# A change to a kernel

A Trainium2 kernel in raw Bass. Each change is traced through the code before it is run; then its result is given, and at the end why.

## The inputs

From the reference program:

~~~python
kernel_name = 'mk_gnn_ffn_d2_gnn_r8_006e86'
~~~

The reference program's inputs, by name, type and shape:

~~~text
x: float32 [1250, 512]
src: int32 [21250]
dst: int32 [21250]
edge_attr_128: float32 [21250, 128]
L0_gnn_Wk: float32 [512, 256]
L0_gnn_bk: float32 [256]
L0_gnn_Wq: float32 [512, 256]
L0_gnn_bq: float32 [256]
L0_gnn_Wv: float32 [512, 256]
L0_gnn_bv: float32 [256]
L0_gnn_Wa: float32 [256, 512]
L0_gnn_ba: float32 [512]
L0_gnn_Wf: float32 [512, 512]
L0_gnn_bf: float32 [512]
L0_ffn_router_w: float32 [64, 512]
L0_ffn_bias: float32 [64]
L0_ffn_shared_w_gate: float32 [2, 256, 512]
L0_ffn_shared_w_up: float32 [2, 256, 512]
L0_ffn_shared_w_down: float32 [2, 512, 256]
L0_ffn_w_gate: float32 [64, 256, 512]
L0_ffn_w_up: float32 [64, 256, 512]
L0_ffn_w_down: float32 [64, 512, 256]
L1_gnn_W1: float32 [512, 640]
L1_gnn_b1: float32 [512]
L1_gnn_W2: float32 [512, 512]
L1_gnn_b2: float32 [512]
L1_gnn_W_ih: float32 [1536, 512]
L1_gnn_W_hh: float32 [1536, 512]
L1_gnn_b_ih: float32 [1536]
L1_gnn_b_hh: float32 [1536]
L1_gnn_gamma: float32 [512]
L1_gnn_beta: float32 [512]
L1_gnn_run_mean: float32 [512]
L1_gnn_run_var: float32 [512]
L1_ffn_grid: float32 [12]
L1_ffn_w1_base: float32 [256, 512]
L1_ffn_w1_spline: float32 [256, 512, 8]
L1_ffn_w2_base: float32 [512, 256]
L1_ffn_w2_spline: float32 [512, 256, 8]
~~~

## The kernel

This version passes the check below. Parts that the changes do not touch are left out, as marked.

~~~python
from contextlib import ExitStack
import concourse.bass as bass
from concourse import mybir
ALU = mybir.AluOpType
ACT = mybir.ActivationFunctionType
AX_X = mybir.AxisListType.X
F32 = mybir.dt.float32
F32R = mybir.dt.float32r
F16 = mybir.dt.float16
I32 = mybir.dt.int32
U32 = mybir.dt.uint32
RMAX = bass.bass_isa.ReduceOp.max
P = 128
N = 1250
D = 512
KD = D // P
NB = 10
B = N // NB
E = 21250
T = E // B
TU = 4
U = -(-T // TU)
W = 125
ED = 128
H, DH = 8, 32
HV = H * DH
NE, TOPK = 64, 6
# ... lines 28 to 35 left out
SPANS = [(0, 512), (512, 512), (1024, N - 1024)]
# ... lines 37 to 46 left out
class Core:
    def __init__(self, nc, ctx):
        self.nc, self.sems, self.loads = nc, [], []
        sb = lambda name, shape, dt: ctx.enter_context(nc.sbuf_tensor(name, shape, dt))
        self.xT = sb("xT", [P, KD, N], F32)
        self.nT = sb("nT", [P, KD, N], F32)
        self.par = sb("par", [P, NPAR], F32)
        self.ident = sb("ident", [P, P], F32)
        self.meanw = sb("meanw", [P, P], F32)
        self.iota16 = sb("iota16", [B, N + W + 1], F16)
        self.zero16 = sb("zero16", [1, 512], F16)
        self.eps = sb("eps", [P, 1], F32)
# ... lines 59 to 68 left out
        self.ps = ctx.enter_context(nc.psum_tensor("ps", [P, 8, 512], F32))
        self.psf = self.ps[:, :, :].rearrange("p b c -> p (b c)")
    def sem(self, name):
        self.sems.append(self.nc.alloc_semaphore(name=name))
        return self.sems[-1]
# ... lines 74 to 77 left out
    def ahead(self, stack, name, shape, source):
        buf = stack.enter_context(self.nc.sbuf_tensor(name, shape, F32))
        self.loads.append((buf, source, self.sem(name + "_in")))
# ... lines 81 to 84 left out
def block_range(c, eng, b):
    lo = eng.value_load(c.tab[0:1, b:b + 1], min_val=0, max_val=U - 1)
    hi = eng.value_load(c.tab[0:1, NB + b:NB + b + 1], min_val=1, max_val=U)
    off = eng.value_load(c.tab[0:1, 2 * NB + b:2 * NB + b + 1], min_val=0, max_val=U * NB + U)
    return lo, hi, off
# ... lines 90 to 92 left out
    before = eng.value_load(c.utab[0:1, 2 * U + u:2 * U + u + 1], min_val=0, max_val=U * NB)
# ... lines 94 to 96 left out
def setup(c, d):
    nc = c.nc
    s_const, s_fill, s_pad = (c.sem("su_" + n) for n in ("const", "fill", "pad"))
    c.s_idx, c.s_x = c.sem("su_idx"), c.sem("su_x")
    with nc.Block() as block:
        @block.sync
        def _(sp):
            sp.dma_start(c.dstI[:, :], d["dst"]).then_inc(c.s_idx, 16)
            sp.wait_ge(s_pad, 1)
            sp.dma_start(c.srcI[:, 0:T], d["src"]).then_inc(c.s_idx, 16)
            sp.dma_start(c.xT[:, :, :], d["xT"]).then_inc(c.s_x, 16)
            sp.dma_start(c.par[:, :], d["par"]).then_inc(c.s_x, 16)
        @block.gpsimd
        def _(pool):
            pool.memset(c.srcI[:, :], 0).then_inc(s_pad, 1)
            pool.memset(c.ident[:, :], 0.0).then_inc(s_fill, 1)
            pool.memset(c.zero16[:, :], 0.0)
            pool.memset(c.meanw[:, :], 1.0 / D)
            pool.memset(c.eps[:, :], 1e-5)
            pool.memset(c.one[:, :], 1.0)
            pool.iota(c.iota16[:, :], pattern=[[1, N + W + 1]], base=0, channel_multiplier=0,
                      allow_small_or_imprecise_dtypes=True)
            pool.wait_ge(s_fill, 1)
            pool.affine_select(out=c.ident[:, :], in_=c.ident[:, :], compare_op=ALU.not_equal, fill=1.0,
                               base=0, pattern=[[-1, P]], channel_multiplier=1).then_inc(s_const, 1)
            pool.wait_ge(s_const, 1)
def unit_ranges(c, room):
    at = [0]
    def cut(parts, *shape):
        size = 1
        for n in shape:
# ... lines 128 to 130 left out
        return t if len(shape) == 1 else t.rearrange("p (a b) -> p a b", a=shape[0])
    both = cut(P, 2, U * TU)
    most = cut(P, 2, U * TU)
    thr = cut(1, NB, U)
    tile_no = cut(1, NB, U)
    hi_u = cut(1, 2, U)
    c1 = cut(1, NB, U)
    c2 = cut(1, NB, U)
    lo, hi, cnt, tabf = cut(1, NB), cut(1, NB), cut(1, NB), cut(1, 3 * NB)
    ublo, ubhi, ucnt, uone, upre = (cut(1, U) for _ in range(5))
    s_both, s_most, s_step, s_iota = (c.sem("ur_" + n) for n in ("both", "most", "step", "iota"))
# ... lines 142 to 145 left out
                  allow_small_or_imprecise_dtypes=True).then_inc(s_iota, 1)
        pool.wait_ge(s_both, 2)
        pool.partition_all_reduce(most[:, :, :], both[:, :, :], P, RMAX).then_inc(s_most, 1)
    def dve_part(dve):
        done = [0]
        def then(ins):
            done[0] += 1
            ins.then_inc(s_step, 1)
            dve.wait_ge(s_step, done[0])
        dve.memset(c.dstF[:, :], -1.0)
        dve.memset(c.srcF[:, :], -1.0)
        dve.memset(c.dstN[:, :], 1.0)
        then(dve.memset(both[:, :, :], -1e6))
        dve.wait_ge(c.s_idx, 32)
        then(dve.tensor_copy(c.dstF[:, 0:T], c.dstI[:, :]))
        dve.tensor_copy(c.srcF[:, 0:T], c.srcI[:, 0:T])
        dve.tensor_scalar(c.dstN[:, 0:T], c.dstF[:, 0:T], -1.0, None, ALU.mult)
        dve.tensor_copy(both[0:B, 0, 0:T], c.dstF[:, 0:T]).then_inc(s_both, 1)
        dve.tensor_scalar(both[0:B, 1, 0:T], c.dstF[:, 0:T], -1.0, None, ALU.mult).then_inc(s_both, 1)
        dve.wait_ge(s_most, 1)
        dve.wait_ge(s_iota, 1)
        then(dve.tensor_reduce(hi_u[:, :, :], most[0:1, :, :].rearrange("p a (u q) -> p a u q", q=TU),
                               AX_X, ALU.max))
        up = hi_u[0:1, 0:1, :].broadcast_to([1, NB, U])
        dn = hi_u[0:1, 1:2, :].broadcast_to([1, NB, U])
        then(dve.tensor_tensor(c1[:, :, :], up, thr[:, :, :], ALU.is_ge))
        then(dve.scalar_tensor_tensor(c2[:, :, :], dn, float(B - 1), thr[:, :, :], ALU.add, ALU.add))
        then(dve.scalar_tensor_tensor(c2[:, :, :], c2[:, :, :], 0.0, c1[:, :, :], ALU.is_ge, ALU.mult))
        then(dve.scalar_tensor_tensor(c1[:, :, :], tile_no[:, :, :], -1000.0, c2[:, :, :],
                                      ALU.add, ALU.mult))
        then(dve.tensor_reduce(lo[:, :], c1[:, :, :], AX_X, ALU.min))
        then(dve.tensor_scalar(lo[:, :], lo[:, :], 1000.0, float(U - 1), ALU.add, ALU.min))
        then(dve.scalar_tensor_tensor(c1[:, :, :], tile_no[:, :, :], 1.0, c2[:, :, :], ALU.add, ALU.mult))
        then(dve.tensor_reduce(hi[:, :], c1[:, :, :], AX_X, ALU.max))
        then(dve.scalar_tensor_tensor(hi[:, :], lo[:, :], 1.0, hi[:, :], ALU.add, ALU.max))
        then(dve.tensor_tensor(cnt[:, :], hi[:, :], lo[:, :], ALU.subtract))
        then(dve.memset(tabf[:, 2 * NB:2 * NB + 1], float(U)))
        for b in range(1, NB):
            a = 2 * NB + b
            then(dve.tensor_tensor(tabf[:, a:a + 1], tabf[:, a - 1:a], cnt[:, b - 1:b], ALU.add))
        then(dve.tensor_tensor(tabf[:, 2 * NB:], tabf[:, 2 * NB:], lo[:, :], ALU.subtract))
        then(dve.tensor_copy(tabf[:, 0:NB], lo[:, :]))
        then(dve.tensor_copy(tabf[:, NB:2 * NB], hi[:, :]))
        then(dve.tensor_copy(c.tab[:, :], tabf[:, :]))
        top, low = hi_u[0:1, 0, :], hi_u[0:1, 1, :]
        then(dve.tensor_scalar(ublo[:, :], low, -1.0, None, ALU.mult))
        then(dve.tensor_tensor(ubhi[:, :], top, ublo[:, :], ALU.subtract))
        reach = ubhi[:, :].rearrange("p (o u) -> p o u", o=1).broadcast_to([1, NB, U])
        then(dve.tensor_tensor(c1[:, :, :], reach, thr[:, :, :], ALU.is_ge))
        then(dve.tensor_reduce(ucnt[:, :], c1[:, :, :].rearrange("p b u -> p u b"), AX_X, ALU.add))
        then(dve.memset(uone[:, :], 1.0))
        then(dve.tensor_tensor_scan(upre[:, :], uone[:, :], ucnt[:, :], 0.0, ALU.mult, ALU.add))
        then(dve.tensor_tensor(upre[:, :], upre[:, :], ucnt[:, :], ALU.subtract))
        dve.tensor_copy(c.utab[:, 0:U], ublo[:, :])
        dve.tensor_copy(c.utab[:, U:2 * U], ucnt[:, :])
        then(dve.tensor_copy(c.utab[:, 2 * U:], upre[:, :]))
# ... lines 202 to 253 stand in the diff
        for k in range(kt):
            mm = pe.matmul(c.psf[:, at + a:at + a + w], weight(k, m), source(k)[:, a:a + w],
                           start=(k == 0), stop=(k == kt - 1))
    return mm
def tile_sum(c, bank, rows=P):
    return c.psf[0:rows, bank * 512:bank * 512 + N]
def attention(c, d):
    nc = c.nc
    with ExitStack() as ctx:
        sb = lambda name, shape, dt: ctx.enter_context(nc.sbuf_tensor(name, shape, dt))
        acc = sb("acc", [P, KD, N], F32)
        aggT, den = acc[:, 0:2, :], acc[:, 2:4, :]
        mid = ctx.enter_context(ExitStack())
        sm = lambda name, shape, dt: mid.enter_context(nc.sbuf_tensor(name, shape, dt))
        vs = sm("vs", [B, NB, H, 2 * DH], F32)
        count = sm("count", [B, NB, N], F32)
        by_head = lambda t: t.rearrange("p (h d) -> p h d", d=DH)
        all_k = lambda t, w: t.rearrange("p (o n) -> p o n", o=1).broadcast_to([P, KD, w])
        PIECES = [("qk", i, j) for i in range(len(SPANS)) for j in range(4)] + [("v", b, 0) for b in range(NB)]
        QK = 4 * len(SPANS)
        sizes = (8, 2, 2, 2, 2, 2, 1, 1, 1, 1)
        GROUPS = [range(sum(sizes[:b]), sum(sizes[:b + 1])) for b in range(NB)]
        FIRST, ROT, HL = 3, 5, 4
        bank = lambda r: FIRST + r % ROT
        with ExitStack() as cx:
            sf = lambda name, shape, dt: cx.enter_context(nc.sbuf_tensor(name, shape, dt))
            wqkv = sf("wqkv", [P, 3, KD, HV], F32)
            rstd = sf("rstd0", [P, N], F32)
            hl = sf("qkhl", [P, HL, 2, 512], F32R)
            dst1 = sf("dst1", [B, TU, B], F16)
            src1 = sf("src1", [B, TU, N], F16)
            s_wqkv, s_mean, s_cent, s_sq, s_var, s_std, s_rstd, s_norm, s_mm, s_hi, s_ev, s_tab, s_hot, s_free, \
                s_full, s_out = (c.sem("fr_" + n) for n in ("wqkv", "mean", "cent", "sq", "var", "std", "rstd", "norm",
                                                            "mm", "hi", "ev", "tab", "hot", "free", "full", "out"))
            s_st = [c.sem(f"fr_st{i}") for i in range(HL)]
            pool_ranges, dve_ranges = unit_ranges(c, acc[:, :, :].rearrange("p k n -> p (k n)"))
            mean, var = c.psf[:, 0:N], c.psf[:, 1536:1536 + N]
            block = cx.enter_context(nc.Block())
            @block.gpsimd
            def _(pool):
                pool_ranges(pool)
                pool.memset(vs[:, :, :, DH:], 1.0)
            @block.sync
            def _(sp):
                sp.dma_start(wqkv[:, :, :, :], d["wqkv"]).then_inc(s_wqkv, 16)
                for r in range(QK):
                    _, i, j = PIECES[r]
                    a, w = SPANS[i]
                    sp.wait_ge(s_ev, r + 1)
                    for part in range(2):
                        sp.dma_start(d["qk"][j // 2, part, j % 2 * P:j % 2 * P + P, a:a + w],
                                     hl[:, r % HL, part, 0:w].bitcast(F32)).then_inc(s_st[r % HL], 16)
                for i in range(HL):
                    sp.wait_ge(s_st[i], 32 * len(range(i, QK, HL)))
            @block.tensor
            def _(pe):
                pe.sem_inc(s_free, 2 + 2 * U)
                def piece(r):
# ... lines 312 to 314 left out
                    if kind == "qk":
                        a, w = SPANS[i]
                        pe.wait_ge(s_norm, i + 1)
                        for k in range(KD):
                            mm = pe.matmul(c.ps[:, bank(r), 0:w], wqkv[:, j // 2, k, j % 2 * P:j % 2 * P + P],
                                           c.nT[:, k, a:a + w], start=(k == 0), stop=(k == KD - 1))
                    else:
                        for k in range(KD):
                            mm = pe.matmul(c.ps[0:B, bank(r), 0:HV], c.nT[:, k, i * B:i * B + B], wqkv[:, 2, k, :],
# ... lines 324 to 326 left out
                for a, w in SPANS:
                    for k in range(KD):
                        mm = pe.matmul(mean[:, a:a + w], c.meanw[:, :], c.xT[:, k, a:a + w],
                                       start=(k == 0), stop=(k == KD - 1))
                    mm.then_inc(s_mean, 1)
                for i, (a, w) in enumerate(SPANS):
                    pe.wait_ge(s_sq, i + 1)
                    for k in range(KD):
                        mm = pe.matmul(var[:, a:a + w], c.meanw[:, :], acc[:, k, a:a + w],
                                       start=(k == 0), stop=(k == KD - 1))
                    mm.then_inc(s_var, 1)
                pe.wait_ge(s_wqkv, 16)
                pe.wait_ge(s_std, len(SPANS))
                for b in range(NB):
# ... lines 341 to 346 left out
                    lo, hi, off = block_range(c, pe, b)
                    for a, w in SPANS:
                        pe.matmul(c.psf[0:B, a:a + w], c.zero16[0:1, 0:B], c.zero16[0:1, 0:w],
                                  start=True, stop=False, skip_group_check=True)
                    with pe.Fori(lo, hi) as u:
                        for h in range(TU // 2):
                            pe.wait_ge(s_hot, (u + off) * 2 + h + 1)
                            for q in (2 * h, 2 * h + 1):
                                for a, w in SPANS:
                                    mm = pe.matmul(c.psf[0:B, a:a + w], dst1[:, q, :],
                                                   src1[:, q, a:a + w], start=False, stop=False,
                                                   skip_group_check=True)
                            mm.then_inc(s_free, 1)
                    for a, w in SPANS:
                        mm = pe.matmul(c.psf[0:B, a:a + w], c.zero16[0:1, 0:B], c.zero16[0:1, 0:w],
                                       start=False, stop=True, skip_group_check=True)
                    mm.then_inc(s_full, 1)
            @block.scalar
            def _(act):
                def high(r):
                    kind, i, j = PIECES[r]
                    if kind == "qk":
                        w = SPANS[i][1]
# ... lines 370 to 372 left out
                        act.activation(hl[:, r % HL, 0, 0:w], c.ps[:, bank(r), 0:w], ACT.Identity,
                                       bias=c.p("bq" if j < 2 else "bk", j % 2)).then_inc(s_hi, 1)
                for i, (a, w) in enumerate(SPANS):
                    act.wait_ge(s_cent, i + 1)
                    act.activation(acc[:, :, a:a + w], c.nT[:, :, a:a + w], ACT.Square).then_inc(s_sq, 1)
                for i, (a, w) in enumerate(SPANS):
                    act.wait_ge(s_var, i + 1)
                    act.activation(rstd[:, a:a + w], var[:, a:a + w], ACT.Sqrt, bias=c.eps[:, 0:1])\
                        .then_inc(s_std, 1)
# ... lines 382 to 388 left out
            def _(dve):
# ... lines 390 to 392 left out
                def evict(r):
                    kind, i, j = PIECES[r]
                    if kind == "qk":
                        w = SPANS[i][1]
                        dve.wait_ge(s_hi, r + 1)
                        dve.scalar_tensor_tensor(hl[:, r % HL, 1, 0:w], c.ps[:, bank(r), 0:w],
# ... lines 399 to 401 left out
                    else:
                        dve.wait_ge(s_mm, r + 1)
                        dve.tensor_tensor(vs[:, i, :, 0:DH], by_head(c.ps[0:B, bank(r), 0:HV]),
                                          by_head(c.p("bv", rows=B)), ALU.add).then_inc(s_ev, 1)
                for i, (a, w) in enumerate(SPANS):
                    dve.wait_ge(s_mean, i + 1)
                    dve.tensor_tensor(c.nT[:, :, a:a + w], c.xT[:, :, a:a + w], all_k(mean[:, a:a + w], w),
                                      ALU.subtract).then_inc(s_cent, 1)
                for i, (a, w) in enumerate(SPANS):
                    dve.wait_ge(s_std, i + 1)
                    dve.reciprocal(rstd[:, a:a + w], rstd[:, a:a + w]).then_inc(s_rstd, 1)
                    dve.wait_ge(s_rstd, i + 1)
                    dve.tensor_tensor(c.nT[:, :, a:a + w], c.nT[:, :, a:a + w], all_k(rstd[:, a:a + w], w), ALU.mult)\
                        .then_inc(s_norm, 1)
                for r in GROUPS[0]:
                    evict(r)
                for b in range(NB):
                    lo, hi, off = block_range(c, dve, b)
# ... lines 420 to 437 left out
        s_sc, s_ex, s_wt, s_av, s_raw, s_res = (c.sem("at_" + n) for n in ("sc", "ex", "wt", "av", "raw", "res"))
        s_stk = [c.sem(f"at_stk{i}") for i in range(4)]
        s_out = [c.sem(f"at_out{i}") for i in range(2)]
        scale = DH ** -0.5
# ... lines 442 to 450 left out
        with nc.Block() as block:
            @block.gpsimd
            def _(pool):
                for k in range(KD):
                    pool.tensor_tensor(c.xT[:, k, :], c.xT[:, k, :], c.nT[:, k, :], ALU.add).then_inc(s_res, 1)
            @block.sync
            def _(sp):
                def stack(head):
                    y = head % 4
                    for g in range(P // DH):
                        for to, which, part in ((qs, 0, g // 2), (ks, 1, g % 2)):
                            sp.dma_start(to[g * DH:g * DH + DH, y, :].bitcast(F32),
                                         d["qk"][which, part, head * DH:head * DH + DH, :]).then_inc(s_stk[y], 16)
# ... lines 464 to 482 left out
            def _(pe):
# ... lines 484 to 502 left out
                def values(t):
# ... lines 504 to 507 left out
                    for a, w in SPANS:
                        for y in range(2):
                            mm = pe.matmul(c.psf[y * 2 * DH:y * 2 * DH + 2 * DH, a:a + w], vs[:, b, 2 * pair + y, :],
                                           pair_weights(t)[:, y, a:a + w], start=(b == 0), stop=(b == NB - 1),
                                           skip_group_check=True)
# ... lines 513 to 520 left out
            def _(act):
                def take(pair):
# ... lines 523 to 525 left out
                    act.activation(raw[:, pair % 2, :], c.psf[:, 0:N], ACT.Copy).then_inc(s_raw, 1)
                for t in range(STEPS):
# ... lines 528 to 531 left out
                    for i, part in enumerate(PARTS):
                        act.wait_ge(s_sc, 3 * t + i + 1)
                        at, to = pair_scores(part), pair_weights(t)
                        if part == "rests":
                            ins = act.activation(to[:, :, MAIN:], at.rearrange("p (y n) -> p y n", y=2), ACT.Exp,
                                                 scale=scale)
# ... lines 538 to 544 left out
            def _(dve):
                for t in range(STEPS):
                    for y in range(2):
                        dve.wait_ge(s_ex, 3 * t + y + 2)
                        to = pair_weights(t)[:, y, :]
                        dve.tensor_tensor(to, to, count[:, t % NB, :], ALU.mult)\
                            .then_inc(s_wt, 1)
# ... lines 552 to 555 left out
        s_w, s_d, s_r, s_m1, s_m2, s_a1, s_a2 = (
            c.sem("ao_" + n) for n in ("w", "d", "r", "m1", "m2", "a1", "a2"))
        with nc.Block() as block:
            @block.sync
            def _(sp):
                sp.dma_start(waf[:, :, :], d["waf"]).then_inc(s_w, 16)
            @block.tensor
            def _(pe):
                pe.wait_ge(s_w, 16)
                for i, (a, w) in enumerate(SPANS):
                    for bank, first, kt, source, ready, full in ((0, 0, 2, aggT, 2 * (i + 1), s_m1),
                                                                 (KD, 2, KD, o1, KD * (i + 1), s_m2)):
                        pe.wait_ge(s_r if bank == 0 else s_a1, ready)
                        for m in range(KD):
                            if i and bank:
                                pe.wait_ge(s_a2, KD * (i - 1) + m + 1)
                            for k in range(kt):
                                mm = pe.matmul(c.ps[:, bank + m, 0:w], waf[:, first + k, m * P:m * P + P],
                                               source[:, k, a:a + w], start=(k == 0), stop=(k == kt - 1))
                            mm.then_inc(full, 1)
            @block.vector
            def _(dve):
                for i, (a, w) in enumerate(SPANS):
                    for k in range(2):
                        n, dn, ag = 2 * i + k, den[:, k, a:a + w], aggT[:, k, a:a + w]
                        dve.scalar_tensor_tensor(dn, dn, 0.0, dn, ALU.is_equal, ALU.add).then_inc(s_d, 1)
                        dve.wait_ge(s_d, 2 * n + 1)
                        dve.reciprocal(dn, dn).then_inc(s_d, 1)
                        dve.wait_ge(s_d, 2 * n + 2)
                        dve.scalar_tensor_tensor(ag, ag, 0.0, dn, ALU.max, ALU.mult).then_inc(s_r, 1)
                for i, (a, w) in enumerate(SPANS):
                    dve.wait_ge(s_a2, KD * (i + 1))
                    dve.tensor_tensor(c.xT[:, :, a:a + w], c.xT[:, :, a:a + w], o2[:, :, a:a + w], ALU.add)
            @block.scalar
            def _(act):
                for i, (a, w) in enumerate(SPANS):
                    for bank, to, bias, full, done in ((0, o1, "ba", s_m1, s_a1), (KD, o2, "bf", s_m2, s_a2)):
                        for m in range(KD):
                            act.wait_ge(full, KD * i + m + 1)
                            act.activation(to[:, m, a:a + w], c.ps[:, bank + m, 0:w], ACT.Relu, bias=c.p(bias, m))\
                                .then_inc(done, 1)
def routing(c, d, wexp, s_rgu, s_rdn, ahead):
    nc = c.nc
    with ExitStack() as ctx:
        sb = lambda name, shape, dt: ctx.enter_context(nc.sbuf_tensor(name, shape, dt))
# ... lines 601 to 621 left out
        before = sb("before", [B, B], F16)
        ones16 = sb("ones16", [B, B], F16)
        zero = sb("zero", [P, 2 * D], F32)
        s_lg, s_t, s_te, s_gu, s_sg, s_h, s_rank, s_dn, s_x, s_ex0, s_ex, s_mask, s_step, s_entry, \
            s_const, s_zero, s_init, s_scat, s_fill = (c.sem("ro_" + n) for n in (
                "lg", "t", "te", "gu", "sg", "h", "rank", "dn", "x", "ex0", "ex", "mask", "step",
                "entry", "const", "zero", "init", "scat", "fill"))
        s_rs = [c.sem(f"ro_rs{i}") for i in range(RS)]
        with nc.Block() as block:
            @block.sync
            def _(sp):
                sp.wait_ge(s_zero, 1)
                sp.dma_start(d["slots"].rearrange("(p r) t -> p (r t)", p=P), zero[:, 0:(CH + 1) * 2])\
                    .then_inc(s_init, 16)
                sp.dma_start(d["yrows"][DUMP:DUMP + 1, :], zero[0:1, 0:D]).then_inc(s_init, 16)
                for b in range(NB):
                    sp.wait_ge(s_te, b + 1)
                    sp.dma_start(d["nrows"][b * B:b * B + B, :], rows[:, b % RS, :]).then_inc(s_rs[b % RS], 16)
                for q in range(2):
                    sp.dma_start(wexp[:, q, 0:WGU], d["wexp"][q, :, 0:WGU]).then_inc(s_rgu[q], 16)
                    sp.dma_start(wexp[:, q, WGU:], d["wexp"][q, :, WGU:]).then_inc(s_rdn[q], 16)
                for i in range(RS):
                    sp.wait_ge(s_rs[i], 16 * len(range(i, NB, RS)))
                sp.wait_ge(s_init, 32)
            @block.gpsimd
            def _(pool):
                pool.memset(zero[:, :], 0.0).then_inc(s_zero, 1)
                pool.memset(ones16[:, :], 1.0).then_inc(s_fill, 1)
                pool.iota(ecol[:, :, :], pattern=[[0, NB], [2, NE]], base=0, channel_multiplier=0,
                          allow_small_or_imprecise_dtypes=True)
                pool.iota(tok[:, :], pattern=[[B, NB]], base=0, channel_multiplier=1,
                          allow_small_or_imprecise_dtypes=True)
                pool.wait_ge(s_fill, 1)
                pool.affine_select(out=before[:, :], in_=ones16[:, :], compare_op=ALU.is_gt, fill=0.0,
                                   base=0, pattern=[[1, B]], channel_multiplier=-1).then_inc(s_const, 1)
                pool.wait_ge(s_init, 32)
                for b in range(NB):
                    pool.wait_ge(s_entry, b + 1)
                    for k in range(TOPK):
                        pool.indirect_dma_start(
                            d["slots"], bass.IndirectOffsetOnAxis(ap=c.kidx[:, b, k:k + 1], axis=0),
                            entry[:, b, k, :], None, bounds_check=DUMP - 1, oob_is_err=False).then_inc(s_scat, 16)
                pool.wait_ge(s_scat, 16 * NB * TOPK)
# ... lines 665 to 712 left out
            def _(act):
                act.wait_ge(s_ex0, 1)
                act.activation(ex[:, :, :], ex[:, :, :], ACT.Exp).then_inc(s_ex, 1)
                for b in range(NB):
                    act.wait_ge(s_t, b + 1)
                    if b >= RS:
                        act.wait_ge(s_rs[b % RS], 16 * (b // RS))
                    act.activation(rows[:, b % RS, :], c.ps[0:B, b % 2, :], ACT.Copy).then_inc(s_te, 1)
                for m in range(FS // P):
                    act.wait_ge(s_gu, 2 * m + 1)
                    if m >= 2:
                        act.wait_ge(s_h, m - 1)
                    act.activation(sg[:, m % 2, :], tile_sum(c, 0), ACT.Silu).then_inc(s_sg, 1)
            @block.vector
            def _(dve):
# ... lines 728 to 739 left out
                dve.tensor_tensor(ex[:, :, :], ex[:, :, :], spread(mx[:, :]), ALU.subtract).then_inc(s_ex0, 1)
# ... lines 741 to 757 left out
                def hidden(m):
                    dve.wait_ge(s_gu, 2 * m + 2)
                    dve.wait_ge(s_sg, m + 1)
                    dve.tensor_tensor(hs[:, m, :], sg[:, m % 2, :], tile_sum(c, 3), ALU.mult).then_inc(s_h, 1)
# ... lines 762 to 783 left out
                for m in range(KD):
                    dve.wait_ge(s_dn, m + 1)
                    dve.scalar_tensor_tensor(c.xT[:, m, :], tile_sum(c, m % 2 * 3), 1.0 / SH, c.xT[:, m, :],
                                             ALU.mult, ALU.add).then_inc(s_x, 1)
def experts(c, d, wexp, s_rgu, s_rdn):
    nc = c.nc
    NQ = 4
    with ExitStack() as ctx:
        sb = lambda name, shape, dt: ctx.enter_context(nc.sbuf_tensor(name, shape, dt))
# ... lines 793 to 803 left out
        s_tab, s_idx, s_idn, s_go, s_t, s_xh, s_xl, s_gu, s_sg, s_he, s_hh, s_hl, s_dn, s_y = (
            c.sem("ex_" + n) for n in ("tab", "idx", "idn", "go", "t", "xh", "xl", "gu", "sg", "he", "hh", "hl",
                                       "dn", "y"))
        s_ghi, s_glo, s_dhi, s_dlo = (c.sem("ex_" + n) for n in ("ghi", "glo", "dhi", "dlo"))
        s_g = [c.sem(f"ex_g{i}") for i in range(2)]
        s_st = [c.sem(f"ex_st{i}") for i in range(NQ)]
        ydst = d["yrows"][0:DUMP, :].rearrange("(p e) f -> p e f", p=CH)
        GU, DN = slice(0, WGU), slice(WGU, WEXP)
        with nc.Block() as block:
# ... lines 813 to 839 left out
            def _(pool):
                pool.wait_ge(s_idx, 1)
                with pool.Fori(0, NE // 2) as i:
                    for q in range(2):
                        pool.wait_ge(s_t, i * 2 + q + 1)
                        pool.tensor_copy(idn[:, q, :], idx[:, bass.ds(i * 4 + 2 * q, 2)]).then_inc(s_idn, 1)
                        pool.wait_ge(s_idn, i * 2 + q + 1)
                        pool.sem_inc(s_go, 1)
                        for h in range(2):
                            pool.indirect_dma_start(
                                xg[:, q, h, :], None, d["nrows"],
                                bass.IndirectOffsetOnAxis(ap=idn[:, q, h:h + 1], axis=0)).then_inc(s_g[q], 16)
# ... lines 852 to 911 left out
            def _(act):
                act.wait_ge(s_idx, 2)
                def weights(e, q, part, raw, size, used, to):
# ... lines 915 to 918 left out
                    act.activation(wh[:, s, part], wexp[:, s, part], ACT.Copy).then_inc(to, 1)
# ... lines 920 to 930 left out
                def silu(e, q):
# ... lines 932 to 935 left out
                    act.activation(sg[:, s, :], c.ps[:, 2 + 2 * s, 0:2 * CAP], ACT.Silu).then_inc(s_sg, 1)
# ... lines 937 to 977 left out
            def _(dve):
# ... lines 979 to 990 left out
                def columns(e, q):
# ... lines 992 to 994 left out
                    dve.tensor_tensor(two(xl[:, s, :, :]), c.ps[:, 0:2, 0:2 * CAP], two(xh[:, s, :, :]).bitcast(F32),
                                      ALU.subtract).then_inc(s_xl, 1)
# ... lines 997 to 1031 left out
    PS = 4
    with ExitStack() as ctx:
        part = ctx.enter_context(nc.sbuf_tensor("part", [B, PS, TOPK, D], F32))
        s_p = [c.sem(f"co_p{i}") for i in range(PS)]
        s_sum, s_x = c.sem("co_sum"), c.sem("co_x")
        with nc.Block() as block:
            @block.gpsimd
            def _(pool):
                for b in range(NB):
                    if b >= PS:
                        pool.wait_ge(s_sum, b - PS + 1)
                    for k in range(TOPK):
                        pool.indirect_dma_start(
                            part[:, b % PS, k, :], None, d["yrows"],
                            bass.IndirectOffsetOnAxis(ap=c.kidx[:, b, k:k + 1], axis=0)).then_inc(s_p[b % PS], 16)
            @block.tensor
            def _(pe):
                for b in range(NB):
                    pe.wait_ge(s_p[b % PS], 16 * TOPK * (b // PS + 1))
                    if b >= 2:
                        pe.wait_ge(s_x, b - 1)
                    for m in range(KD):
                        for k in range(TOPK):
                            mm = pe.matmul(c.ps[:, b % 2, m * B:m * B + B], part[:, b % PS, k, m * P:m * P + P],
                                           c.ident[0:B, 0:B], start=(k == 0), stop=(k == TOPK - 1))
                    mm.then_inc(s_sum, 1)
            @block.vector
            def _(dve):
                for b in range(NB):
                    dve.wait_ge(s_sum, b + 1)
                    to = c.xT[:, :, b * B:b * B + B]
                    dve.tensor_tensor(to, to, c.ps[:, b % 2, 0:KD * B].rearrange("p (m n) -> p m n", n=B),
                                      ALU.add).then_inc(s_x, 1)
def feed_forward(c, d):
    nc = c.nc
    with ExitStack() as ctx:
        c.kidx = ctx.enter_context(nc.sbuf_tensor("kidx", [B, NB, TOPK], U32))
        s_rgu, s_rdn = ([c.sem(f"ex_{n}{q}") for q in range(2)] for n in ("rgu", "rdn"))
# ... lines 1070 to 1077 left out
def edge_network(c, d):
    nc = c.nc
    with ExitStack() as ctx:
        sb = lambda name, shape, dt: ctx.enter_context(nc.sbuf_tensor(name, shape, dt))
# ... lines 1082 to 1085 left out
        s_mm, s_add = (c.sem("ed_" + n) for n in ("mm", "add"))
        s_rs = [c.sem(f"ed_rs{i}") for i in range(2)]
        with nc.Block() as block:
            @block.sync
            def _(sp):
                for b in range(NB):
                    sp.wait_ge(s_add, b + 1)
                    sp.dma_start(d["prows"][b * B:b * B + B, :], rows[:, b % 2, :]).then_inc(s_rs[b % 2], 16)
                for i in range(2):
                    sp.wait_ge(s_rs[i], 16 * NB // 2)
            @block.tensor
            def _(pe):
                pe.wait_ge(s_w1a, 16)
                pe.wait_ge(s_w1b, 16)
                for b in range(NB):
                    if b >= 2:
                        pe.wait_ge(s_add, b - 1)
                    for k in range(KD):
                        mm = pe.matmul(c.ps[0:B, b % 2, :], c.nT[:, k, b * B:b * B + B], w1a[:, k, :],
                                       start=(k == 0), stop=(k == KD - 1))
                    mm.then_inc(s_mm, 1)
            @block.vector
            def _(dve):
                spline_constants(c, dve)
                for b in range(NB):
                    dve.wait_ge(s_mm, b + 1)
                    if b >= 2:
                        dve.wait_ge(s_rs[b % 2], 16 * (b // 2))
                    dve.tensor_tensor(rows[:, b % 2, :], c.ps[0:B, b % 2, :], c.p("b1", rows=B), ALU.add)\
                        .then_inc(s_add, 1)
# ... lines 1116 to 1123 left out
        s_edge, s_pre, s_msg, s_dist, s_hot, s_seg, s_add, s_zero, s_wh, s_wl, s_ah, s_al = (
            c.sem("eg_" + n) for n in ("edge", "pre", "msg", "dist", "hot", "seg", "add", "zero", "wh", "wl", "ah", "al"))
        s_a = [c.sem(f"eg_a{i}") for i in range(2)]
        s_g = [c.sem(f"eg_g{i}") for i in range(4)]
# ... lines 1128 to 1131 left out
        with nc.Block() as block:
            @block.sync
            def _(sp):
                for u in range(U):
                    if u >= 2:
                        sp.wait_ge(s_al, u - 1)
                    w = len(tiles_of(u)) * B
                    sp.dma_start(attr[:, u % 2, 0:w], d["attr"][:, u * TU * B:u * TU * B + w]).then_inc(s_a[u % 2], 16)
            @block.gpsimd
            def _(pool):
                pool.memset(c.ST[:, :, :], 0.0).then_inc(s_zero, 1)
                for t in range(T):
                    p = t // 2
                    if t % 2 == 0 and p >= 4:
                        pool.wait_ge(s_pre, p - 3)
                    pool.indirect_dma_start(
                        pg[:, p % 4, t % 2, :], None, d["prows"],
                        bass.IndirectOffsetOnAxis(ap=c.srcI[:, t:t + 1], axis=0)).then_inc(s_g[p % 4], 16)
# ... lines 1150 to 1183 left out
            def _(dve):
                dve.sem_inc(s_add, 1)
                def split(u):
# ... lines 1187 to 1190 left out
                    dve.tensor_tensor(al[:, u % 2, 0:w], attr[:, u % 2, 0:w], ah[:, u % 2, 0:w].bitcast(F32),
                                      ALU.subtract).then_inc(s_al, 1)
# ... lines 1193 to 1200 left out
                def add(u):
                    base, count, n = unit_windows(c, dve, u)
                    with dve.Fori(0, count) as k:
# ... lines 1204 to 1206 left out
                        dve.tensor_tensor(to, to, c.ps[:, ACC, 0:KD * W].rearrange("p (m n) -> p m n", n=W),
                                          ALU.add).then_inc(s_add, 1)
                dve.wait_ge(s_wh, 1)
                dve.tensor_tensor(wl[:, :], w1b[:, :], wh[:, :].bitcast(F32), ALU.subtract).then_inc(s_wl, 1)
# ... lines 1211 to 1222 left out
            def _(act):
# ... lines 1224 to 1233 left out
                for u in range(U):
# ... lines 1235 to 1242 left out
                    with act.Fori(0, count) as k:
                        act.wait_ge(s_hot, n + k + 1)
                        at = window(c, base, k)
                        for q in range(m):
                            ins = act.activation(dist[:, q, :], c.iota16[:, at], ACT.Square,
                                                 bias=c.dstN[:, u * TU + q:u * TU + q + 1])
# ... lines 1249 to 1251 left out
                        act.activation(hot[:, 0:m, :], dist[:, 0:m, :], ACT.Relu, scale=-1.0,
                                       bias=c.one[0:B, 0:1]).then_inc(s_hot, 1)
def cell(c, d, w2, s_w2):
    nc = c.nc
    with ExitStack() as ctx:
        sb = lambda name, shape, dt: ctx.enter_context(nc.sbuf_tensor(name, shape, dt))
# ... lines 1258 to 1270 left out
        s_whh, s_wih, s_ones, s_diag, s_db, s_dbe, s_mm, s_a, s_free, s_step, s_std, s_r, s_n, s_tn, s_t, s_u, \
            s_x, s_bs = (c.sem("ce_" + n) for n in ("whh", "wih", "ones", "diag", "db", "dbe", "mm", "a", "free",
                                                    "step", "std", "r", "n", "tn", "t", "u", "x", "bs"))
        with nc.Block() as block:
            @block.sync
            def _(sp):
                sp.dma_start(whh[:, :, :], d["whh"]).then_inc(s_whh, 16)
                sp.dma_start(wih[:, :, :], d["wih"]).then_inc(s_wih, 16)
            @block.gpsimd
            def _(pool):
                pool.memset(ones[:, :], 1.0).then_inc(s_ones, 1)
# ... lines 1282 to 1318 left out
            def _(act):
                act.activation(sc[:, :], c.p("var"), ACT.Sqrt, bias=c.eps[:, 0:1]).then_inc(s_std, 1)
                act.wait_ge(s_bs, 1)
                for m in range(KD):
# ... lines 1323 to 1331 left out
                    act.activation(rr[:, :], tile_sum(c, 3), ACT.Sigmoid, bias=bs[:, m:m + 1]).then_inc(s_free, 1)
# ... lines 1333 to 1338 left out
                    act.activation(zz[:, m % 2, :], zz[:, m % 2, :], ACT.Identity, scale=sc[:, m:m + 1],
                                   bias=sh[:, m:m + 1]).then_inc(s_u, 1)
            @block.vector
            def _(dve):
# ... lines 1343 to 1347 left out
                for b in range(NB):
# ... lines 1349 to 1352 left out
                    if b >= 1:
                        dve.wait_ge(s_db, b)
                        dve.tensor_copy(degb[:, (b - 1) * B:b * B], c.ps[:, 6 + (b - 1) % 2, 0:B]).then_inc(s_dbe, 1)
                dve.wait_ge(s_db, NB)
                dve.tensor_copy(degb[:, (NB - 1) * B:], c.ps[:, 6 + (NB - 1) % 2, 0:B]).then_inc(s_dbe, 1)
                dve.wait_ge(s_std, 1)
                then(dve.reciprocal(sc[:, :], sc[:, :]))
                then(dve.tensor_tensor(sc[:, :], sc[:, :], c.p("gamma"), ALU.mult))
                then(dve.tensor_tensor(sh[:, :], sc[:, :], c.p("mean"), ALU.mult))
                then(dve.tensor_tensor(sh[:, :], c.p("beta"), sh[:, :], ALU.subtract))
                dve.tensor_tensor(bs[:, :], c.p("bih")[:, 0:8], c.p("bhh")[:, 0:8], ALU.add).then_inc(s_bs, 1)
                dve.wait_ge(s_dbe, NB)
                for m in range(KD):
                    dve.wait_ge(s_mm, m + 1)
                    dve.scalar_tensor_tensor(aT[:, m, :], degb[:, :], c.p("b2", m), tile_sum(c, m % 2 * 3),
                                             ALU.mult, ALU.add).then_inc(s_a, 1)
                for m in range(KD):
# ... lines 1370 to 1372 left out
                    dve.tensor_tensor(v, v, rr[:, :], ALU.mult).then_inc(s_r, 1)
# ... lines 1374 to 1381 left out
                    dve.tensor_tensor(zz[:, m % 2, :], tt[:, :], v, ALU.add).then_inc(s_t, 1)
                    then(dve.tensor_tensor(c.xT[:, m, :], c.xT[:, m, :], c.nT[:, m, :], ALU.add))
                    dve.wait_ge(s_u, m + 1)
                    dve.tensor_tensor(c.xT[:, m, :], c.xT[:, m, :], zz[:, m % 2, :], ALU.add).then_inc(s_x, 1)
# ... lines 1386 to 1392 left out
def spline_constants(c, dve):
    s_step, done = c.sem("kc_step"), [0]
# ... lines 1395 to 1419 left out
def spline_network(c, d):
    nc = c.nc
    with ExitStack() as ctx:
        sb = lambda name, shape, dt: ctx.enter_context(nc.sbuf_tensor(name, shape, dt))
# ... lines 1424 to 1426 left out
        XW, WIDE = KD * B, (KD + KH) * B
# ... lines 1428 to 1432 left out
        sq, ra, rb, lf, rt = (sb("k" + n, [P, 2, WIDE], F32) for n in ("sq", "ra", "rb", "lf", "rt"))
        ft = sb("ft", [P, RF, WIDE], F32)
        src = sb("ksrc", [P, 2, WIDE], F32)
        s_ws1, s_ws1o, s_ws2, s_x, s_sq, s_cube, s_r, s_lf, s_rt, s_ft, s_si, s_mm, s_sum, s_h, s_o = (
            c.sem("kn_" + n) for n in ("ws1", "ws1o", "ws2", "x", "sq", "cube", "r", "lf", "rt", "ft", "si", "mm",
# ... lines 1438 to 1444 left out
        def passes(eng, one, end=NB):
# ... lines 1446 to 1452 left out
        def scale(eng, w, i):
            return eng.tensor_scalar(w[:, :, 1 + i, :], w[:, :, 1 + i, :], kcol(C0, i), None, ALU.mult)
        with nc.Block() as block:
            @block.gpsimd
            def _(pool):
                def inputs(t, y):
                    if not fixed(t) or t >= 2:
                        pool.wait_ge(s_cube, (t - 1) * NKNOT + 2)
                        pool.wait_ge(s_si, t - 1)
                    chunk = slice(t * B, t * B + B) if fixed(t) else bass.ds(t * B, B)
                    pool.tensor_copy(src[:, y, 0:XW].rearrange("p (k n) -> p k n", n=B), c.nT[:, :, chunk])\
                        .then_inc(s_x, 1)
                inputs(0, 0)
                pool.wait_ge(s_w2, 16)
                for i in range(NBAS):
                    scale(pool, w2, i).then_inc(s_ws2, 1)
                def one(t, y):
                    if not fixed(t) or t + 1 < NB:
                        inputs(t + 1, 1 - y)
                passes(pool, one, NB - 2)
            @block.vector
            def _(dve):
# ... lines 1475 to 1478 left out
                for i in range(0, NBAS, 2):
                    scale(dve, w1, i).then_inc(s_ws1, 1)
                def output(t, y):
                    dve.wait_ge(s_sum, t + 1)
                    to = c.xT[:, :, (t - 2) * B:(t - 1) * B] if fixed(t) else c.xT[:, :, bass.ds((t - 2) * B, B)]
                    dve.tensor_tensor(to, to, c.ps[:, 2 + y, 0:KD * B].rearrange("p (m n) -> p m n", n=B),
                                      ALU.add).then_inc(s_o, 1)
                def one(t, y):
# ... lines 1487 to 1492 left out
                    def cubes(j):
                        dve.wait_ge(s_sq, t * NKNOT + j + 1)
                        dve.scalar_tensor_tensor(cube[:, j % RT, cs], x, kcol(NEG, j), sq[:, j % 2, cs],
                                                 ALU.add, ALU.mult).then_inc(s_cube, 1)
                    for j in range(4):
                        cubes(j)
                    for i in range(NBAS):
# ... lines 1500 to 1502 left out
                        dve.scalar_tensor_tensor(lf[:, r, cs], cube[:, i % RT, cs], 0.0, ra[:, r, cs],
                                                 ALU.max, ALU.subtract).then_inc(s_lf, 1)
                        dve.wait_ge(s_r, m * 2 + 2)
                        dve.wait_ge(s_cube, t * NKNOT + i + 5 + 2)
                        dve.scalar_tensor_tensor(rt[:, r, cs], cube[:, (i + 4) % RT, cs], 0.0, rb[:, r, cs],
                                                 ALU.min, ALU.add).then_inc(s_rt, 1)
# ... lines 1509 to 1511 left out
                        dve.scalar_tensor_tensor(ft[:, (1 + i) % RF, cs], rt[:, r, cs], kcol(KAP, i), lf[:, r, cs],
                                                 ALU.mult, ALU.max).then_inc(s_ft, 1)
# ... lines 1514 to 1518 left out
            def _(act):
# ... lines 1520 to 1523 left out
                def one(t, y):
# ... lines 1525 to 1530 left out
                    def square(j):
                        act.wait_ge(s_cube, t * NKNOT + j + 1)
                        act.activation(sq[:, j % 2, cs], x, ACT.Square, bias=kcol(NEG, j)).then_inc(s_sq, 1)
# ... lines 1534 to 1552 left out
            def _(pe):
                pe.sem_inc(s_mm, RF)
                def one(t, y):
# ... lines 1556 to 1566 left out
                    for f in range(NF):
# ... lines 1568 to 1571 left out
                        for w, K, first, M, out in layers:
# ... lines 1573 to 1577 left out
                            for m in range(M):
                                for k in range(K):
                                    a = (first + k) * B
                                    mm = pe.matmul(out[:, m * B:m * B + B], w[:, k, f, m * P:m * P + P],
                                                   ft[:, f % RF, a:a + B], start=False, stop=False,
                                                   skip_group_check=True)
# ... lines 1584 to 1589 left out
def finish(c, d):
    s_out = c.sem("out")
    with c.nc.Block() as block:
        @block.sync
        def _(sp):
            sp.dma_start(d["out"], c.xT[:, :, :]).then_inc(s_out, 16)
            sp.wait_ge(s_out, 16)
# ... lines 1597 to 1608 left out
    a["xT"] = tile(v["x"].T)
# ... lines 1610 to 1648 left out
    for name, shape in (("slots", ((CH + 1) * P, 2)), ("nrows", (N, D)), ("yrows", (DUMP + 1, D)), ("prows", (N, D)),
                        ("qk", (2, 2, HV, N))):
# ... lines 1651 to 1655 left out
~~~

## The check

Each version is built for the chip and then run in the instruction-level simulator with its race detector on. The run must end, and the outputs must be finite and agree with the reference within bounds. A version can fail by a data race, a semaphore race, a deadlock, NaN or inf, wrong values, a read of memory that it has not written, or a refusal by the build. The simulator fills memory that was never written with NaN and refuses most reads of bytes that still belong to an earlier tile.

## Change 1, to the kernel above

~~~diff
--- before.py
+++ after.py
@@ -202,52 +202,111 @@
     return pool_part, dve_part
 def layernorm(c, name):
     nc = c.nc
+    LW, PER = 2 * B, 2
+    LS = N // LW
     with ExitStack() as ctx:
-        sq = ctx.enter_context(nc.sbuf_tensor(name + "sq", [P, KD, N], F32))
-        rstd = ctx.enter_context(nc.sbuf_tensor(name + "rstd", [P, N], F32))
-        s_mean, s_cent, s_sq, s_var, s_std, s_rstd = (
-            c.sem(name + n) for n in ("mean", "cent", "sq", "var", "std", "rstd"))
-        mean, var = c.psf[:, 0:N], c.psf[:, 1536:1536 + N]
-        all_k = lambda t, w: t.rearrange("p (o n) -> p o n", o=1).broadcast_to([P, KD, w])
+        sb = lambda n, shape: ctx.enter_context(nc.sbuf_tensor(name + n, shape, F32))
+        sq = sb("sq", [P, KD, N])
+        part = sb("part", [P, 2, N])
+        rstd = sb("rstd", [B, NB])
+        s_p1, s_p2, s_px, s_mean, s_cent, s_sq, s_var, s_std, s_rstd, s_wide = (
+            c.sem(name + n) for n in ("p1", "p2", "px", "mean", "cent", "sq", "var", "std", "rstd", "wide"))
+        mean, wide = c.psf[:, 0:N], c.psf[:, 2048:2048 + N]
+        var = c.ps[0:B, 3, 0:NB]
+        all_k = lambda t: t.rearrange("p (o n) -> p o n", o=1).broadcast_to([P, KD, LW])
+        span = lambda i: slice(i * LW, i * LW + LW)
         loads, c.loads = c.loads, []
+        def pieces(i):
+            a, end = i * LW, i * LW + LW
+            cut = end // 512 * 512
+            return [(a, cut), (cut, end)] if a < cut < end else [(a, end)]
         with nc.Block() as block:
             @block.sync
             def _(sp):
                 for buf, source, s in loads:
                     sp.dma_start(buf[(slice(None),) * len(buf.shape)], source).then_inc(s, 16)
+            @block.gpsimd
+            def _(pool):
+                for i in range(LS):
+                    w = span(i)
+                    pool.tensor_tensor(part[:, 0, w], c.xT[:, 0, w], c.xT[:, 1, w], ALU.add).then_inc(s_p1, 1)
+                    pool.tensor_tensor(part[:, 1, w], c.xT[:, 2, w], c.xT[:, 3, w], ALU.add).then_inc(s_p2, 1)
+                    pool.wait_ge(s_p1, i + 1)
+                    pool.wait_ge(s_p2, i + 1)
+                    pool.tensor_tensor(part[:, 0, w], part[:, 0, w], part[:, 1, w], ALU.add).then_inc(s_px, 1)
             @block.tensor
             def _(pe):
-                for a, w in SPANS:
-                    for k in range(KD):
-                        mm = pe.matmul(mean[:, a:a + w], c.meanw[:, :], c.xT[:, k, a:a + w],
-                                       start=(k == 0), stop=(k == KD - 1))
+                def average(i):
+                    pe.wait_ge(s_px, i + 1)
+                    for a, end in pieces(i):
+                        mm = pe.matmul(mean[:, a:end], c.meanw[:, :], part[:, 0, a:end], start=True, stop=True,
+                                       skip_group_check=True)
                     mm.then_inc(s_mean, 1)
-                for i, (a, w) in enumerate(SPANS):
+                def variance(i):
                     pe.wait_ge(s_sq, i + 1)
-                    for k in range(KD):
-                        mm = pe.matmul(var[:, a:a + w], c.meanw[:, :], sq[:, k, a:a + w],
-                                       start=(k == 0), stop=(k == KD - 1))
+                    for b in range(i * PER, i * PER + PER):
+                        for k in range(KD):
+                            mm = pe.matmul(var[:, b:b + 1], sq[:, k, b * B:b * B + B], c.meanw[:, 0:1],
+                                           start=(k == 0), stop=(k == KD - 1), skip_group_check=True)
                     mm.then_inc(s_var, 1)
+                def widen(i):
+                    pe.wait_ge(s_rstd, i + 1)
+                    for a, end in pieces(i):
+                        for b in range(i * PER, i * PER + PER):
+                            lo, hi = max(a, b * B), min(end, b * B + B)
+                            if lo < hi:
+                                mm = pe.matmul(wide[:, lo:hi], rstd[:, b:b + 1].broadcast_to([B, P]),
+                                               c.ident[0:B, lo - b * B:hi - b * B], start=True, stop=True,
+                                               skip_group_check=True)
+                    mm.then_inc(s_wide, 1)
+                average(0)
+                average(1)
+                for i in range(LS):
+                    variance(i)
+                    if i + 2 < LS:
+                        average(i + 2)
+                    if i:
+                        widen(i - 1)
+                widen(LS - 1)
             @block.vector
             def _(dve):
-                for i, (a, w) in enumerate(SPANS):
+                def center(i):
+                    w = span(i)
                     dve.wait_ge(s_mean, i + 1)
-                    dve.tensor_tensor(c.nT[:, :, a:a + w], c.xT[:, :, a:a + w], all_k(mean[:, a:a + w], w),
-                                      ALU.subtract).then_inc(s_cent, 1)
-                for i, (a, w) in enumerate(SPANS):
+                    dve.tensor_tensor(c.nT[:, :, w], c.xT[:, :, w], all_k(mean[:, w]), ALU.subtract).then_inc(s_cent, 1)
+                def invert(i):
                     dve.wait_ge(s_std, i + 1)
-                    dve.reciprocal(rstd[:, a:a + w], rstd[:, a:a + w]).then_inc(s_rstd, 1)
-                    dve.wait_ge(s_rstd, i + 1)
-                    dve.tensor_tensor(c.nT[:, :, a:a + w], c.nT[:, :, a:a + w], all_k(rstd[:, a:a + w], w), ALU.mult)
+                    cols = rstd[:, i * PER:i * PER + PER]
+                    dve.reciprocal(cols, cols).then_inc(s_rstd, 1)
+                def scale(i):
+                    w = span(i)
+                    dve.wait_ge(s_wide, i + 1)
+                    dve.wait_ge(s_cent, i + 1)
+                    dve.tensor_tensor(c.nT[:, :, w], c.nT[:, :, w], all_k(wide[:, w]), ALU.mult)
+                center(0)
+                center(1)
+                for i in range(LS):
+                    invert(i)
+                    if i + 2 < LS:
+                        center(i + 2)
+                    if i:
+                        scale(i - 1)
+                scale(LS - 1)
             @block.scalar
             def _(act):
-                for i, (a, w) in enumerate(SPANS):
+                def square(i):
+                    w = span(i)
                     act.wait_ge(s_cent, i + 1)
-                    act.activation(sq[:, :, a:a + w], c.nT[:, :, a:a + w], ACT.Square).then_inc(s_sq, 1)
-                for i, (a, w) in enumerate(SPANS):
+                    act.activation(sq[:, :, w], c.nT[:, :, w], ACT.Square).then_inc(s_sq, 1)
+                def root(i):
                     act.wait_ge(s_var, i + 1)
-                    act.activation(rstd[:, a:a + w], var[:, a:a + w], ACT.Sqrt, bias=c.eps[:, 0:1])\
-                        .then_inc(s_std, 1)
+                    act.activation(rstd[:, i * PER:i * PER + PER], var[:, i * PER:i * PER + PER], ACT.Sqrt,
+                                   bias=c.eps[0:B, 0:1]).then_inc(s_std, 1)
+                square(0)
+                for i in range(LS):
+                    if i + 1 < LS:
+                        square(i + 1)
+                    root(i)
 def linear(c, pe, weight, source, m, kt, bank):
     at = bank * 512
     for a, w in SPANS:
~~~

### Trace

1. The diff is one hunk, which rewrites `layernorm`:
- Constants and buffers: `LW` = 250, `PER` = 2, `LS` = 5. `part` [128, 2, 1250] is new, and `rstd` shrinks to [125, 10]. The semaphores `s_p1`, `s_p2`, `s_px` and `s_wide` are new.
- PSUM: `mean` is `psf[:, 0:1250]` (banks 0 to 2), `var` is `ps[0:125, 3, 0:10]` (bank 3), `wide` is `psf[:, 2048:3298]` (banks 4 to 6).
- GpSimd: adds the four k-slices of `c.xT` into `part[:, 0, w]`.
- PE: `average`, `variance`, `widen`, interleaved.
- DVE: `center`, `invert`, `scale`, interleaved.
- ACT: `square`, `root`, interleaved.

2. Pieces and banks. `pieces(0)`: end 250, cut 0, one piece (0, 250). `pieces(1)`: end 500, cut 0, one piece (250, 500). `pieces(2)`: end 750, cut 512, pieces (500, 512) and (512, 750). `pieces(3)`: end 1000, cut 512, below a = 750, so one piece (750, 1000). `pieces(4)`: end 1250, cut 1024, pieces (1000, 1024) and (1024, 1250). No matmul output crosses a bank. Spans 0, 1 and the start of 2 share bank 0 of `mean`; the rest of 2, span 3 and the start of 4 share bank 1. Offset 2048 is the start of bank 4, so `wide` has the same pattern in banks 4 to 6. The old spans of 512 each had a bank of their own.

3. Space. `part` adds 10000 bytes per partition, `rstd` drops from 5000 to 40. The other live buffers are left out, so no total can be formed.

4. Operands. GpSimd touches only `part` and `c.xT`, both SBUF. `variance` takes `sq[:, k, b*B:b*B+B]` [128, 125] as stationary and `c.meanw[:, 0:1]` as moving, giving [125, 1], which fits `var[:, b:b + 1]`. `widen` takes a [125, 128] broadcast as stationary and `c.ident[0:B, ...]` as moving, both from partition 0, giving 128 partitions. Whether a zero step on the stationary operand is accepted, the Trainium skill does not say; this stays open. `center` and `scale` each have one PSUM input.

5. GpSimd order. The third add reads both halves after `pool.wait_ge(s_p1, i + 1)` and `pool.wait_ge(s_p2, i + 1)`. Each trip writes its own columns. `average(i)` reads after `pe.wait_ge(s_px, i + 1)`. `part` is written before it is read on all five trips.

6. Values. `meanw` holds 1/512, so `average` sums 128 partitions of a four-way sum and gives the mean. `variance` gives the mean of squares per token in column b. `widen` gives out[m, n] = rstd[n, b], the token's factor on all partitions. For span 2: piece (500, 512) takes b = 4 with ident columns 0:12; piece (512, 750) takes b = 4 with lo 512, hi 625, columns 12:125, then b = 5 with columns 0:125. Each `start=True` clears the bits of its bank but not the data, and each `var` group of four matmuls closes before the next opens. The arithmetic holds.

7. Deadlock? PE order: average 0, average 1, variance 0, average 2, variance 1, average 3, widen 0, variance 2, average 4, widen 1, variance 3, widen 2, variance 4, widen 3, widen 4. DVE order: center 0, center 1, invert 0, center 2, invert 1, center 3, scale 0, invert 2, center 4, scale 1, invert 3, scale 2, invert 4, scale 3, scale 4. ACT order: square 0, square 1, root 0, square 2, root 1, and so on to root 4.
First trips: variance 0 needs square 0, which needs center 0, which needs average 0. Invert 0 needs root 0, behind square 1, which needs center 1, earlier on DVE. Root 1 is behind square 2, which needs center 2, ahead of invert 1. Middle: invert 2 needs root 2, behind square 3 (center 3, earlier) and variance 2, behind widen 0 (invert 0, earlier). Last: invert 4 needs variance 4, behind widen 2 (invert 2). Every semaphore has one incrementing engine and reaches 5. No cycle forms.

8. Bank 0 of `mean`: is the PE write of span 1 ordered against the DVE read of span 0? The PE lines are `average(0)` then `average(1)`. The only wait in `average(1)` is `pe.wait_ge(s_px, 2)`, raised by GpSimd. It writes `mean[:, 250:500]`, bank 0, all 128 partitions. `center(0)` waits on `dve.wait_ge(s_mean, 1)` only and reads `mean[:, 0:250]`, bank 0, the same quadrants. PE first waits on something downstream of center 0 in `variance(0)` (`s_sq` >= 1), which comes after `average(1)`. DVE first waits for `s_mean` >= 2 in `center(1)`, after its read. Neither access precedes the other by any semaphore. The Trainium skill, "PSUM — Partial Sum Buffer", states that two engines on one bank and quadrant at once collide even on disjoint columns, that the hardware does not arbitrate, and that PSUM is to be guarded by bank rather than address. This pair is an unguarded bank conflict, on the first trip.

9. Does it repeat? `average(2)` writes `mean[:, 500:512]` in bank 0 behind `variance(0)`, which implies center 0 only; center 1 reads bank 0 columns 250:500 unordered against it. `average(3)` writes bank 1 knowing only center 1, while center 2 reads 512:750 there. `average(4)` writes 1000:1024 in bank 1 knowing only center 2, against center 3.

10. Bank 3. `root(0)` reads `var[:, 0:2]` after `s_var` >= 1. `variance(1)` writes `var[:, 2:4]` after `s_sq` >= 2, which comes from square 1, issued ahead of root 0 on ACT. Nothing orders root 0 against that write: a PE and ACT conflict in bank 3.

11. Banks 4 to 6. `widen(1)` writes bank 4 columns 250:500 after `s_rstd` >= 2, from invert 1, which stands ahead of `scale(0)` on DVE. `scale(0)` reads bank 4 columns 0:250. Unordered again.

12. SBUF hazards. `scale(i)` overwrites `c.nT[:, :, w]`: `s_cent` >= i + 1 covers center i, and `s_wide` >= i + 1 follows from widen i, invert i, root i, variance i and `s_sq` >= i + 1, which covers the read by square i. `invert` waits on `s_std`, `widen` on `s_rstd`. The removed `dve.wait_ge(s_rstd, i + 1)` is replaced by that chain. These close.

13. Weighing. Values, written-before-read and progress all close. The zero-step stationary operand is an open chance of a refusal, with no rule against it. The missing order between PE writes and DVE or ACT reads in shared banks is present on every schedule and on several trips. The first such pair is `average(1)` against `center(0)` in bank 0. The forecast is a data race through a PSUM bank conflict, with a pass possible if the detector judges by bytes alone.

Verdict before the run: it fails with a data race (chance of passing: 30 in 100).

### Result

The version failed with a data race.

~~~text
PsumBankConflict: PSUM bank conflict (core 0): PE WRITE(ps) and the earlier DVE READ(ps) both use PSUM bank 0, partitions 0-31, and nothing orders them: the earlier instruction is DVE instruction #593 and engine PE is only synchronized with DVE instructions through #592.
Prior Instruction I-3509 : DVE TensorTensor wait:S[ln1_mean]>=1 out=[dt.float32@nT_set:[[5000, 128], [1250, 4], [1, 250]]] in=[dt.float32@xT_set:[[5000, 128], [1250, 4], [1, 250]], dt.float32@ps_set:[[4096, 128], [0, 4], [1, 250]]] op=AluOpType.subtract  update:S[ln1_cent]++1
Current Instruction I-3435 :  PE Matmult wait:S[ln1_px]>=2 out=[dt.float32@ps_set+250:[[4096, 128], [1, 250]]] in=[dt.float32@ln1_part_set+250:[[2500, 128], [1, 250]], dt.float32@meanw_set:[[128, 128], [1, 128]]] start_tensor_calc=True stop_tensor_calc=True tile_size=(128, 128) tile_position=(0, 0)  update:S[ln1_mean]++1
~~~

## Trying a fix

Step 8 found this fault. The Current Instruction I-3435 is `average(1)`, writing `ps_set+250` after `ln1_px` >= 2. The Prior Instruction I-3509 is `center(0)`, DVE instruction #593, reading bank 0, while PE is synchronized only through #592. Steps 9 to 11 list the sibling pairs.

~~~diff
--- before.py
+++ after.py
@@ -212,13 +212,10 @@
         s_p1, s_p2, s_px, s_mean, s_cent, s_sq, s_var, s_std, s_rstd, s_wide = (
             c.sem(name + n) for n in ("p1", "p2", "px", "mean", "cent", "sq", "var", "std", "rstd", "wide"))
-        mean, wide = c.psf[:, 0:N], c.psf[:, 2048:2048 + N]
-        var = c.ps[0:B, 3, 0:NB]
+        mean = lambda i: c.ps[:, i % 2, 0:LW]
+        var = lambda i: c.ps[0:B, 2 + i % 2, 0:PER]
+        wide = lambda i: c.ps[:, 4 + i % 2, 0:LW]
         all_k = lambda t: t.rearrange("p (o n) -> p o n", o=1).broadcast_to([P, KD, LW])
         span = lambda i: slice(i * LW, i * LW + LW)
         loads, c.loads = c.loads, []
-        def pieces(i):
-            a, end = i * LW, i * LW + LW
-            cut = end // 512 * 512
-            return [(a, cut), (cut, end)] if a < cut < end else [(a, end)]
         with nc.Block() as block:
             @block.sync
@@ -239,7 +236,6 @@
                 def average(i):
                     pe.wait_ge(s_px, i + 1)
-                    for a, end in pieces(i):
-                        mm = pe.matmul(mean[:, a:end], c.meanw[:, :], part[:, 0, a:end], start=True, stop=True,
-                                       skip_group_check=True)
+                    mm = pe.matmul(mean(i), c.meanw[:, :], part[:, 0, span(i)], start=True, stop=True,
+                                   skip_group_check=True)
                     mm.then_inc(s_mean, 1)
                 def variance(i):
@@ -247,16 +243,14 @@
                     for b in range(i * PER, i * PER + PER):
                         for k in range(KD):
-                            mm = pe.matmul(var[:, b:b + 1], sq[:, k, b * B:b * B + B], c.meanw[:, 0:1],
+                            mm = pe.matmul(var(i)[:, b - i * PER:b - i * PER + 1], sq[:, k, b * B:b * B + B], c.meanw[:, 0:1],
                                            start=(k == 0), stop=(k == KD - 1), skip_group_check=True)
                     mm.then_inc(s_var, 1)
                 def widen(i):
                     pe.wait_ge(s_rstd, i + 1)
-                    for a, end in pieces(i):
-                        for b in range(i * PER, i * PER + PER):
-                            lo, hi = max(a, b * B), min(end, b * B + B)
-                            if lo < hi:
-                                mm = pe.matmul(wide[:, lo:hi], rstd[:, b:b + 1].broadcast_to([B, P]),
-                                               c.ident[0:B, lo - b * B:hi - b * B], start=True, stop=True,
-                                               skip_group_check=True)
+                    for y in range(PER):
+                        b = i * PER + y
+                        mm = pe.matmul(wide(i)[:, y * B:y * B + B], rstd[:, b:b + 1].broadcast_to([B, P]),
+                                       c.ident[0:B, 0:B], start=True, stop=True,
+                                       skip_group_check=True)
                     mm.then_inc(s_wide, 1)
                 average(0)
@@ -274,5 +268,5 @@
                     w = span(i)
                     dve.wait_ge(s_mean, i + 1)
-                    dve.tensor_tensor(c.nT[:, :, w], c.xT[:, :, w], all_k(mean[:, w]), ALU.subtract).then_inc(s_cent, 1)
+                    dve.tensor_tensor(c.nT[:, :, w], c.xT[:, :, w], all_k(mean(i)), ALU.subtract).then_inc(s_cent, 1)
                 def invert(i):
                     dve.wait_ge(s_std, i + 1)
@@ -283,5 +277,5 @@
                     dve.wait_ge(s_wide, i + 1)
                     dve.wait_ge(s_cent, i + 1)
-                    dve.tensor_tensor(c.nT[:, :, w], c.nT[:, :, w], all_k(wide[:, w]), ALU.mult)
+                    dve.tensor_tensor(c.nT[:, :, w], c.nT[:, :, w], all_k(wide(i)), ALU.mult)
                 center(0)
                 center(1)
@@ -301,5 +295,5 @@
                 def root(i):
                     act.wait_ge(s_var, i + 1)
-                    act.activation(rstd[:, i * PER:i * PER + PER], var[:, i * PER:i * PER + PER], ACT.Sqrt,
+                    act.activation(rstd[:, i * PER:i * PER + PER], var(i), ACT.Sqrt,
                                    bias=c.eps[0:B, 0:1]).then_inc(s_std, 1)
                 square(0)
~~~

Adjacent spans now use different banks: 0 and 1 for means, 2 and 3 for variances, 4 and 5 for factors. Reuse is ordered by existing chains: `average(i + 2)` follows `center(i)` through square i, `variance(i + 2)` follows `root(i)` through square i + 2, and `widen(i + 2)` follows `scale(i)` through `invert(i + 2)`. No wait, count or SBUF byte is added. The remaining risk is a fault later in the run that the stop hid, or the chained ordering not being credited. Chance of passing: 88 in 100.

The patched version passed the check.

The run confirms that the new bank layout passes, chained ordering included; the patched version was not run on a chip. The patch cures the fault: adjacent spans write different banks, and each reuse follows the last read through waits already present. No wait is added and the interleaving stays; only the contiguous layout of `mean`, `var` and `wide` is given up. No run tested the `var` and `wide` hunks alone.

## Why change 1 failed

The rule comes from the Trainium skill, "PSUM — Partial Sum Buffer": two engines on one bank and quadrant at once collide even on disjoint columns. In the earlier kernel the `SPANS` start at 0, 512 and 1024, so each span had its own bank. On a chip (not run), an overlap would raise `PSUM_COLLISION`, and the DVE read could return wrong means.

The trace in hindsight. Step 8 decided it, and it holds: it named the pair that the message prints. The result settles two doubts. The checker judges by bank and quadrant, not by bytes (step 13). The build accepts the zero-step stationary operand `rstd[:, b:b + 1].broadcast_to([B, P])` (step 4), and the patched version passes with it in the simulator. The conflicts of steps 9 to 11 hold against the code, but the failing run stopped before reporting them; the patched version removes them together with the first. Step 3 left the space total open on left-out lines; the build did not refuse.

To carry over. When a change cuts a PSUM result into spans narrower than a bank, map every span to its bank and check that any two accesses to one bank and quadrant by different engines among PE, DVE and ACT, reads and writes alike, are ordered through semaphores, directly or by a chain, disjoint columns included.
